# A change to a kernel

A Trainium2 kernel in raw Bass. Each change is traced through the code before it is run; then its result is given, and at the end why.

## The inputs

From the reference program:

~~~python
kernel_name = 'mk_adaln_d1_jaxref_r8_52db2d'
~~~

The reference program's inputs, by name, type and shape:

~~~text
L0_attn_x: float32 [8, 1024, 128]
L0_attn_Wq: float32 [128, 128]
L0_attn_Wk: float32 [128, 128]
L0_attn_Wv: float32 [128, 128]
L0_attn_Wbeta: float32 [128, 16]
L0_attn_b_beta: float32 [16]
L0_attn_Wo: float32 [128, 128]
L0_attn_b_o: float32 [128]
L0_attn_ln_g: float32 [128]
L0_attn_ln_b: float32 [128]
L0_ffn_ln_gamma: float32 [128]
L0_ffn_ln_beta: float32 [128]
L0_ffn_gate_w: float32 [8, 128]
L0_ffn_w1: float32 [8, 256, 128]
L0_ffn_w2: float32 [8, 128, 256]
L0_c: float32 [8, 128]
L0_wmod: float32 [128, 768]
~~~

## The kernel

This version passes the check below. Parts that the changes do not touch are left out, as marked.

~~~python
from contextlib import ExitStack
import concourse.bass as bass
from concourse import mybir
F32 = mybir.dt.float32
F32R = mybir.dt.float32r
U32 = mybir.dt.uint32
ALU = mybir.AluOpType
ACT = mybir.ActivationFunctionType
AX_X = mybir.AxisListType.X
P = 128
TILES = 4
TOK = TILES * P
# ... lines 13 to 15 left out
SPLIT = (0, 1, 3)
class Group:
# ... lines 18 to 24 left out
    def slot(self):
# ... lines 26 to 32 left out
def exists(group):
    return not isinstance(group.b, int) or group.number >= 0
def nth(group, per, n):
    return (2 * per) * group.b + (per * group.k + n)
def turn(group, by=16):
    return by * group.b + by * (group.k // 2 + 1)
def adaln_moe_kernel(nc, x, cT, wmod, wq, wk, wv, wbeta, b_beta, wo, vectors, gateT,
                     w1T, w2T, out):
    GROUPS = x.shape[0]
    BATCHES = cT.shape[1]
    HEADS = wbeta.shape[1]
    D = P // HEADS
    E = gateT.shape[1]
    assert GROUPS == 2 * BATCHES and E == 8
    with ExitStack() as ctx:
        def sb(name, shape, dt=F32):
            return ctx.enter_context(nc.sbuf_tensor(name, shape, dt))
        def psum(name, shape):
            return ctx.enter_context(nc.psum_tensor(name, shape, F32))
        def sem(name):
            return ctx.enter_context(nc.semaphore(name))
        up_ps = psum("up_ps", [P, 3, TOK])
        down_ps = psum("down_ps", [P, 2, TOK])
# ... lines 56 to 71 stand in the diff
        Q, K, V, BETA, OUT = range(5)
        wq_sb = sb("wq_sb", [P, P])
        wv_sb = sb("wv_sb", [P, P])
        wbeta_sb = sb("wbeta_sb", [P, HEADS])
        head_sums = sb("head_sums", [P, 2, HEADS])
        cols = sb("cols", [P, 6])
        half_b_beta = sb("half_b_beta", [P, 1])
# ... lines 79 to 94 left out
        scale_h = sb("scale_h", [P, BATCHES])
        rows = sb("rows", [P, BATCHES, 4, P])
        SCALE_A, SHIFT_A, SCALE_B, SHIFT_B = range(4)
        x_tm = sb("x_tm", [P, 2, TOK])
        ln1_bn = sb("ln1_bn", [P, TILES, 6])
        ln1_mv = sb("ln1_mv", [P, TILES, 2])
        ln1_ve = sb("ln1_ve", [P, TILES])
        ln1_r = sb("ln1_r", [P, TILES])
        ln1_neg = sb("ln1_neg", [P, TILES])
        ln1_nmr = sb("ln1_nmr", [P, TILES])
        n1_tm = sb("n1_tm", [P, TOK])
        h_cm = sb("h_cm", [P, TOK])
        h_hi = sb("h_hi", [P, TOK], F32R)
        h_lo = sb("h_lo", [P, TOK], F32R)
        beta_tanh = sb("beta_tanh", [P, TOK])
        beta_cm = sb("beta_cm", [P, TOK])
        vsum_cm = sb("vsum_cm", [P, TOK])
        kv_cm = sb("kv_cm", [P, TOK])
        state_cm = sb("state_cm", [P, 2, TOK])
        o_cm = sb("o_cm", [P, TOK])
        o_hi = sb("o_hi", [P, TOK], F32R)
        o_lo = sb("o_lo", [P, TOK], F32R)
        z_cm = sb("z_cm", [P, TOK])
        xb_tm = sb("xb_tm", [P, 2, TOK])
        lnz_bn = sb("lnz_bn", [P, TILES, 6])
# ... lines 120 to 125 stand in the diff
        ln2_bn = sb("ln2_bn", [P, TILES, 6])
# ... lines 127 to 132 stand in the diff
        ln3_bn = sb("ln3_bn", [P, TILES, 6])
        ln3_mv = sb("ln3_mv", [P, TILES, 2])
        ln3_ve = sb("ln3_ve", [P, TILES])
        ln3_r = sb("ln3_r", [P, TILES])
        raw_logits = sb("raw_logits", [P, TILES, E])
        scaled_logits = sb("scaled_logits", [P, TILES, E])
# ... lines 139 to 165 left out
        s_weights = {n: sem("loaded_" + n) for n in
                     ("c", "wmod", "wq", "wk", "wv", "wbeta", "wo", "cols", "gate", "w1", "w2")}
# ... lines 168 to 171 left out
        consts = sem("consts")
# ... lines 173 to 176 left out
        mod_cols_done = sem("mod_cols_done")
# ... lines 178 to 183 left out
        gate_split = sem("gate_split")
# ... lines 185 to 187 left out
        w2_hi_done = sem("w2_hi_done")
        w1_split = sem("w1_split")
        w2_split = sem("w2_split")
# ... lines 191 to 193 left out
        ln1_r_done = sem("ln1_r_done")
        ln1_neg_done = sem("ln1_neg_done")
        ln1_nmr_done = sem("ln1_nmr_done")
        n1_done = sem("n1_done")
        n1_turned = sem("n1_turned")
# ... lines 199 to 201 left out
        beta_ps_done = sem("beta_ps_done")
        v_ps_done = sem("v_ps_done")
        k_ps_done = sem("k_ps_done")
        q_ps_done = sem("q_ps_done")
        beta_tanh_done = sem("beta_tanh_done")
        vsum_done = sem("vsum_done")
        beta_done = sem("beta_done")
        kv_done = sem("kv_done")
        scan_done = sem("scan_done")
        o_done = sem("o_done")
        o_hi_done = sem("o_hi_done")
        o_lo_done = sem("o_lo_done")
        out_ps_done = sem("out_ps_done")
        z_done = sem("z_done")
        xb_done = sem("xb_done")
        z_turned = sem("z_turned")
        lnz_bn_done = sem("lnz_bn_done")
# ... lines 219 to 224 stand in the diff
        ln2_bn_done = sem("ln2_bn_done")
# ... lines 226 to 231 stand in the diff
        ln3_bn_done = sem("ln3_bn_done")
        ln3_mv_done = sem("ln3_mv_done")
        ln3_ve_done = sem("ln3_ve_done")
        ln3_r_done = sem("ln3_r_done")
        logits_ps_done = sem("logits_ps_done")
        logits_read = sem("logits_read")
# ... lines 238 to 254 left out
        comb_em_done = sem("comb_em_done")
        comb_spread = sem("comb_spread")
        h2_turned = sem("h2_turned")
# ... lines 258 to 268 left out
        out_done = sem("out_done")
        block = ctx.enter_context(nc.Block())
        def run(engine, slot):
            def step(experts, late, early):
                for s in range(E):
                    slot(s, experts, late, early)
# ... lines 275 to 286 left out
        def tile(t):
            return slice(t * P, (t + 1) * P)
        def tiles_of(rows):
            return lambda t: rows[:, tile(t)]
# ... lines 291 to 296 left out
        split_before = [sum(e < n for e in SPLIT) for n in range(E + 1)]
        NS = len(SPLIT)
        def first_of_all(g):
            return isinstance(g.b, int) and g.number == 0
        def has_next(g):
            return not (isinstance(g.b, int) and g.number + 1 >= GROUPS)
# ... lines 303 to 310 left out
        def batch_col(cols_of_batches, g):
            batch = g.batch
            return cols_of_batches[:, batch:batch + 1] if isinstance(batch, int) \
                else cols_of_batches[:, bass.ds(batch, 1)]
        def x2_of(g, first=0, width=TOK):
            start = (g.batch % 2) * (2 * TOK) + (g.slot * TOK + first)
            return x2_tm[:, start:start + width] if isinstance(start, int) else x2_tm[:, bass.ds(start, width)]
        def settle(engine):
            engine.nop(nofuse=True)
# ... lines 320 to 323 left out
        def gb_of(g):
            return batch_col(gates[:, 1, :], g)
        @block.sync
        def _(sp):
            def load_x(g):
                if exists(g - 2):
                    sp.wait_ge(n1_done, nth(g - 2, 1, 1))
                    settle(sp)
                    sp.wait_ge(xb_done, nth(g - 2, 1, 1))
                settle(sp)
                sp.dma_start(x_tm[:, g.slot, :], x[g.number]).then_inc(x_loaded[g.slot], 16)
# ... lines 335 to 344 left out
            sp.dma_start(w2[:], w2T).then_inc(s_weights["w2"], 16)
            def slot(s, experts, late, early):
                if s == 1 and early and has_next(early) and not first_of_all(early):
                    load_x(early + 1)
                if s == 0 and experts:
                    sp.wait_ge(comb_em_done, nth(experts, 1, 1))
                    settle(sp)
                    if exists(experts - 1):
                        sp.wait_ge(comb_spread, nth(experts - 1, E, E))
                        settle(sp)
# ... lines 355 to 357 left out
            def store(g):
                sp.wait_ge(out_done, nth(g, 1, 1))
                settle(sp)
                sp.dma_start(out[g.number], out_tm[:, g.slot, :]).then_inc(stored[g.slot], 16)
            run(sp, slot)
# ... lines 363 to 366 left out
        def _(pool):
            nc.gpsimd.memset(ident[:], 0.0).then_inc(ident_zero, 1)
            pool.wait_ge(ident_zero, 1)
            nc.gpsimd.affine_select(out=ident[:], in_=ident[:], compare_op=ALU.not_equal, fill=1.0, base=0,
                                    pattern=[[-1, P]], channel_multiplier=1).then_inc(consts, 1)
            nc.gpsimd.memset(minus_half[:], -0.5).then_inc(consts, 1)
# ... lines 373 to 379 stand in the diff
                nc.gpsimd.tensor_scalar(ve[:], mv[:, :, 1], 1.0, EPS, ALU.mult, ALU.add).then_inc(ve_done, 1)
                pool.wait_ge(ve_done, nth(g, 1, 1))
# ... lines 382 to 395 stand in the diff
                if e >= 4:
                    pool.wait_ge(scaled_done, nth(g, E, e - 3))
                elif exists(g - 1):
                    pool.wait_ge(scaled_done, nth(g - 1, E, e + 5))
                settle(pool)
                nc.gpsimd.partition_broadcast(comb_cm[:, e % 4, :], comb_row[0:1, e * TOK:(e + 1) * TOK], P)\
                    .then_inc(comb_spread, 1)
            def add_expert(g, e):
                pool.wait_ge(scaled_done, nth(g, E, e + 1))
                if e >= 2:
                    pool.wait_ge(sum_done, nth(g, E - 1, e - 1))
                nc.gpsimd.tensor_tensor(sum_cm[:, g.slot, :], sum_cm[:, g.slot, :], scaled_cm[:, e % 2, :], ALU.add)\
                    .then_inc(sum_done, 1)
            def slot(s, experts, late, early):
                if experts and s == 0 and exists(experts - 1):
                    add_expert(experts - 1, E - 1)
# ... lines 412 to 419 stand in the diff
                        pool.wait_ge(q_ps_done, nth(early - 1, 1, 1))
                    nc.gpsimd.tensor_tensor(h_lo[:], h_cm[:], h_hi[:].bitcast(F32), ALU.subtract)\
                        .then_inc(h_lo_done, 1)
                if experts:
                    if s == 0:
                        spread(experts, 0)
                    elif s == 1:
                        spread(experts, 1)
                        spread(experts, 2)
                    elif s < 7:
                        spread(experts, s + 1)
                    if s >= 2:
                        add_expert(experts, s - 1)
# ... lines 433 to 438 stand in the diff
                        elif first_of_all(early - 2):
                            pool.wait_ge(rows_done, BATCHES)
                        if exists(early - 2):
                            pool.wait_ge(x2_done, nth(early - 2, 1, 1))
# ... lines 443 to 450 stand in the diff
        @block.scalar
        def _(act):
            act.dma_start(cols[:, 1:6], vectors).then_inc(s_weights["cols"], 16)
# ... lines 454 to 460 stand in the diff
            def first_norm(g):
# ... lines 462 to 471 stand in the diff
                    act.wait_ge(up_done, nth(g, CHUNKS, c + 1))
                    if f == 0:
                        if e >= 2:
                            act.wait_ge(down_done, nth(g, E, e - 1))
                        elif exists(g - 1):
                            act.wait_ge(down_done, nth(g - 1, E, e + 7))
                    if e in SPLIT:
# ... lines 479 to 482 left out
            def gate_sum(g):
# ... lines 484 to 486 left out
                settle(act)
                nc.scalar.activation(gated_cm[:], sum_cm[:, g.slot, :], ACT.Copy, scale=gb_of(g))\
                    .then_inc(gated_done, 1)
            def copy_rows(b):
                act.wait_ge(rows_ps_done, b + 1)
                nc.scalar.activation(rows[:, b].rearrange("p w c -> p (w c)"), row_bank(b), ACT.Copy)\
                    .then_inc(rows_done, 1)
            def slot(s, experts, late, early):
                if late and first_of_all(late) and s < BATCHES - 1:
# ... lines 496 to 504 left out
                if experts and s == 0:
                    act.wait_ge(comb_turned, nth(experts, 1, 1))
                    if exists(experts - 1):
                        act.wait_ge(row_loaded, nth(experts - 1, 16, 16))
                    nc.scalar.activation(comb_em[:], ps2[0:E * TILES, 0:P], ACT.Copy).then_inc(comb_em_done, 1)
                if experts and s < 7:
# ... lines 511 to 517 stand in the diff
                if early:
                    if s == 0:
                        act.wait_ge(n1_turned, nth(early, 1, 1))
                        if first_of_all(early):
                            act.wait_ge(mod_cols_done, 1)
# ... lines 523 to 529 stand in the diff
                            act.wait_ge(q_ps_done, nth(early - 1, 1, 1))
                        nc.scalar.activation(h_hi[:], h_cm[:], ACT.Copy).then_inc(h_hi_done, 1)
                        if first_of_all(early):
# ... lines 533 to 538 stand in the diff
                        if exists(early - 1):
# ... lines 540 to 552 stand in the diff
                            act.wait_ge(out_ps_done, nth(early - 1, 1, 1))
                        nc.scalar.activation(o_hi[:], o_cm[:], ACT.Copy).then_inc(o_hi_done, 1)
                        if first_of_all(early):
                            copy_rows(0)
                if late:
                    if s == 4:
                        act.wait_ge(h2_turned, nth(late, 1, 1))
                        if exists(late - 2):
                            act.wait_ge(up_done, nth(late - 2, CHUNKS, CHUNKS))
                        nc.scalar.activation(h2_hi[:, late.slot, :], ps2[:], ACT.Copy).then_inc(h2_hi_done, 1)
                    if s == 6:
# ... lines 564 to 566 left out
                        nc.scalar.activation(exp_tanh[:], below[:], ACT.Tanh, scale=0.5 / 2 ** EXP_SQUARINGS)\
                            .then_inc(exp_tanh_done, 1)
            first_norm(Group(0, 0))
            run(act, slot)
            gate_sum(Group(BATCHES - 1, 1))
        @block.vector
        def _(dve):
            done = [0]
            def then(ins):
                done[0] += 1
                ins.then_inc(setup_step, 1)
                dve.wait_ge(setup_step, done[0])
            def first_stats(g):
                dve.wait_ge(x_loaded[g.slot], turn(g))
                stats(g, tiles_of(x_tm[:, g.slot, :]), ln1_bn, ln1_bn_done, ln1_mv, ln1_mv_done, ln1_nmr_done)
            def stats(g, src, bn, bn_done, mv, mv_done, mv_used):
                settle(dve)
                for t in range(TILES):
                    ins = nc.vector.bn_stats(bn[:, t, :], src(t))
                ins.then_inc(bn_done, 1)
                dve.wait_ge(bn_done, nth(g, 1, 1))
                if exists(g - 1):
                    dve.wait_ge(mv_used, nth(g - 1, 1, 1))
                settle(dve)
                for t in range(TILES):
                    ins = nc.vector.bn_aggr(mv[:, t, :], bn[:, t, :])
                ins.then_inc(mv_done, 1)
            first_stats(Group(0, 0))
            dve.wait_ge(silu_tanh_done, 1)
            then(nc.vector.tensor_scalar(c_sig[:], c_tanh[:], 0.5, 0.5, ALU.mult, ALU.add))
            nc.vector.tensor_tensor(silu_c[:], c_sb[:], c_sig[:], ALU.mult).then_inc(silu_done, 1)
            dve.wait_ge(s_weights["cols"], 32)
            nc.vector.tensor_scalar(half_b_beta[:], cols[:, 0:1], 0.5, None, ALU.mult).then_inc(half_b_beta_done, 1)
# ... lines 600 to 604 left out
            nc.vector.tensor_copy(by_head(attn_w[:, BETA, :]), repeated(wbeta_sb[:]))
            dve.wait_ge(s_weights["wv"], 16)
            nc.vector.tensor_reduce(head_sums[:, 0, :], by_head(wv_sb[:]), AX_X, ALU.add)
            dve.wait_ge(mods_ps_done, 1)
            nc.vector.tensor_copy(mods[:, 0, :], ps0[:, 0:BATCHES])
            nc.vector.tensor_scalar(scale_h[:], ps0[:, BATCHES:2 * BATCHES], 1.0, None, ALU.add)\
                .then_inc(mod_cols_done, 1)
            dve.wait_ge(s_weights["wq"], 16)
            then(nc.vector.tensor_reduce(head_sums[:, 1, :], by_head(wq_sb[:]), AX_X, ALU.add))
            nc.vector.tensor_copy(by_head(attn_w[:, V, :]), repeated(head_sums[:, 0, :]))
# ... lines 615 to 618 left out
            nc.vector.tensor_tensor(attn_lo[:], attn_w[:], attn_hi[:].bitcast(F32), ALU.subtract)\
                .then_inc(attn_split, 1)
            dve.wait_ge(mods_ps_done, 2)
            then(nc.vector.tensor_copy(mods[:, 2:].rearrange("p j b -> p (j b)"), ps2[:, 2 * BATCHES:6 * BATCHES]))
            gagb = mods[:, 2:6:3, :]
            then(nc.vector.tensor_scalar(sign[:], gagb, 0.0, 2.0, ALU.is_ge, ALU.mult))
            then(nc.vector.tensor_scalar(sign[:], sign[:], -1.0, None, ALU.add))
            then(nc.vector.tensor_tensor(size[:], gagb, sign[:], ALU.mult))
            nc.vector.scalar_tensor_tensor(out=gates[:], in0=size[:], scalar=GATE_FLOOR, in1=sign[:],
                                           op0=ALU.max, op1=ALU.mult).then_inc(gates_done, 1)
            nc.vector.tensor_scalar(row_cols[:, :, SCALE_B], mods[:, 4, :], 1.0, None, ALU.add)
            nc.vector.tensor_copy(row_cols[:, :, SHIFT_B], mods[:, 3, :])
            dve.wait_ge(gates_done, 1)
            nc.vector.tensor_scalar(row_cols[:, :, SCALE_A], gates[:, 0, :], cols[:, 4:5], None, ALU.mult)
            nc.vector.tensor_scalar(row_cols[:, :, SHIFT_A], gates[:, 0, :], cols[:, 5:6], None, ALU.mult)\
# ... lines 634 to 645 stand in the diff
                if e == 0:
                    if exists(g - 2):
                        dve.wait_ge(gated_done, nth(g - 2, 1, 1))
                    dst = sum_cm[:, g.slot, :]
                else:
                    if e >= 3:
# ... lines 652 to 654 left out
                    dst = scaled_cm[:, e % 2, :]
                nc.vector.tensor_tensor(dst, down_ps[:, e % 2, :], comb_cm[:, e % 4, :], ALU.mult)\
                    .then_inc(scaled_done, 1)
            def gelu_low(g, e):
                dve.wait_ge(gelu_done, nth(g, CHUNKS, 2 * e + 2))
                dve.wait_ge(gelu_hi_done, nth(g, 2 * NS, 2 * split_before[e] + 2))
                nc.vector.tensor_tensor(gelu_lo[:, e % 2], gelu_cm[:, e % 2], gelu_hi[:, e % 2].bitcast(F32),
                                        ALU.subtract).then_inc(gelu_lo_done, 1)
            def add_residual(g):
                dve.wait_ge(gated_turned, nth(g, 1, 1))
                if exists(g - 2):
                    dve.wait_ge(stored[g.slot], turn(g - 2))
                nc.vector.tensor_tensor(out_tm[:, g.slot, :], ps0[:], x2_of(g), ALU.add)\
# ... lines 668 to 678 stand in the diff
                    dve.wait_ge(beta_done, nth(early, 1, 1))
                    dve.wait_ge(kv_done, nth(early, 1, 1))
                    if exists(early - 2):
                        dve.wait_ge(o_done, nth(early - 2, 1, 1))
                    start = 0.0 if early.slot == 0 else state_cm[:, 0, TOK - 1:TOK]
                    nc.vector.tensor_tensor_scan(state_cm[:, early.slot, :], beta_cm[:], kv_cm[:], start,
                                                 ALU.mult, ALU.add).then_inc(scan_done, 1)
                    dve.wait_ge(scan_done, nth(early, 1, 1))
# ... lines 687 to 689 left out
                    nc.vector.tensor_tensor(o_cm[:], ps0[:], state_cm[:, early.slot, :], ALU.mult)\
                        .then_inc(o_done, 1)
                if s == 5:
                    dve.wait_ge(o_hi_done, nth(early, 1, 1))
                    nc.vector.tensor_tensor(o_lo[:], o_cm[:], o_hi[:].bitcast(F32), ALU.subtract)\
                        .then_inc(o_lo_done, 1)
                if s == 2 and first_of_all(early):
# ... lines 697 to 723 stand in the diff
                        dve.wait_ge(rows_done, 1)
                    elif first_of_all(late - 1):
                        dve.wait_ge(rows_done, BATCHES)
                    nc.vector.tensor_tensor(by_tile(nza_tm[:]), by_tile(nz_tm[:]), row_of(SCALE_A, late, TILES),
                                            ALU.mult).then_inc(nza_done, 1)
                    dve.wait_ge(nza_done, nth(late, 1, 1))
                    dve.wait_ge(xb_done, nth(late, 1, 1))
                    nc.vector.tensor_tensor(x2_of(late), nza_tm[:], xb_tm[:, late.slot, :], ALU.add)\
# ... lines 732 to 741 stand in the diff
                    dve.wait_ge(n2c_done, nth(late, 1, 1))
                    if exists(late - 1):
                        dve.wait_ge(h2_turned, nth(late - 1, 1, 1))
                    nc.vector.tensor_tensor(by_tile(h2_tm[:]), by_tile(n2c_tm[:]), row_of(SHIFT_B, late, TILES),
                                            ALU.add).then_inc(h2_done, 1)
                    dve.wait_ge(h2_done, nth(late, 1, 1))
                    stats(late, tiles_of(h2_tm), ln3_bn, ln3_bn_done, ln3_mv, ln3_mv_done, ln3_ve_done)
                if s == 6:
                    dve.wait_ge(logits_ps_done, nth(late, 1, 1))
                    dve.wait_ge(ln3_r_done, nth(late, 1, 1))
                    nc.vector.tensor_reduce(raw_logits[:], ps2[:, 0:2 * TILES * E]
                                            .rearrange("p (t w e) -> p t e w", w=2, e=E), AX_X, ALU.add)\
                        .then_inc(logits_read, 1)
                    dve.wait_ge(logits_read, nth(late, 1, 1))
                    nc.vector.tensor_tensor(scaled_logits[:], raw_logits[:],
                                            ln3_r[:].rearrange("p (t o) -> p t o", o=1).broadcast_to([P, TILES, E]),
                                            ALU.mult).then_inc(logits_scaled, 1)
                    dve.wait_ge(logits_scaled, nth(late, 1, 1))
                    nc.vector.tensor_tensor(logits[:], scaled_logits[:],
                                            gate_bias[:].rearrange("p (o e) -> p o e", o=1)
                                            .broadcast_to([P, TILES, E]), ALU.add).then_inc(logits_done, 1)
                    dve.wait_ge(logits_done, nth(late, 1, 1))
                    settle(dve)
                    for t in range(TILES):
                        ins = nc.vector.max(top[:, t, :], logits[:, t, :])
                    ins.then_inc(top_done, 1)
                    dve.wait_ge(top_done, nth(late, 1, 1))
                    nc.vector.tensor_tensor(below[:], logits[:], top[:, :, 0:1].broadcast_to([P, TILES, E]),
                                            ALU.subtract).then_inc(below_done, 1)
                    for t in range(TILES):
                        ins = nc.vector.max_index(top_ids[:, t, :], top[:, t, :], logits[:, t, :])
                    ins.then_inc(top_ids_done, 1)
# ... lines 774 to 779 left out
                    nc.vector.tensor_scalar(exp_den[:], exp_tanh[:], -1.0, 1.0, ALU.mult, ALU.add).then_inc(den_done, 1)
                    dve.wait_ge(is_top_done, nth(late, 1, 1))
                    nc.vector.tensor_tensor(chosen[:], is_first[:], is_second[:], ALU.add).then_inc(chosen_done, 1)
# ... lines 783 to 787 left out
                    nc.vector.scalar_tensor_tensor(out=powers[:, 0], in0=exp_tanh[:], scalar=1.0, in1=exp_rec[:],
                                                   op0=ALU.add, op1=ALU.mult).then_inc(root_done, 1)
                if s == 7:
                    dve.wait_ge(squared, nth(late, EXP_SQUARINGS, EXP_SQUARINGS))
                    dve.wait_ge(chosen_done, nth(late, 1, 1))
                    nc.vector.tensor_reduce(exp_sum[:], powers[:, EXP_SQUARINGS], AX_X, ALU.add)\
                        .then_inc(exp_sum_done, 1)
                    nc.vector.tensor_tensor(exp_chosen[:], powers[:, EXP_SQUARINGS], chosen[:], ALU.mult)\
                        .then_inc(exp_chosen_done, 1)
                    dve.wait_ge(exp_sum_done, nth(late, 1, 1))
                    nc.vector.reciprocal(exp_sum_rec[:], exp_sum[:]).then_inc(exp_sum_rec_done, 1)
                    dve.wait_ge(exp_sum_rec_done, nth(late, 1, 1))
                    dve.wait_ge(exp_chosen_done, nth(late, 1, 1))
                    if exists(late - 1):
                        dve.wait_ge(comb_turned, nth(late - 1, 1, 1))
                    nc.vector.tensor_tensor(comb_tm[:].rearrange("p e t -> p t e"), exp_chosen[:],
# ... lines 804 to 829 stand in the diff
                    gelu_low(late, 0)
            run(dve, slot)
            scale_expert(Group(BATCHES - 1, 1), E - 1)
            add_residual(Group(BATCHES - 1, 1))
        @block.tensor
        def _(pe):
            pe.wait_ge(s_weights["wmod"], 16)
            pe.wait_ge(silu_done, 1)
            for n in range(6):
                ins = nc.tensor.matmul((ps0 if n < 2 else ps2)[:, n * BATCHES:(n + 1) * BATCHES], wmod_sb[:, n * P:(n + 1) * P], silu_c[:],
                                       start=True, stop=True)
                if n in (1, 5):
                    ins.then_inc(mods_ps_done, 1)
            def product(dst, w_hi, w_lo, x_hi, x_lo):
                nc.tensor.matmul(dst, w_hi, x_hi, start=True, stop=False)
                nc.tensor.matmul(dst, w_lo, x_hi, start=False, stop=False)
                return nc.tensor.matmul(dst, w_hi, x_lo, start=False, stop=True)
            def turn_tiles(dst, src):
                for t in range(TILES):
                    ins = nc.tensor.transpose(dst[:, tile(t)], src[:, tile(t)], ident[:])
                return ins
            def project(dst, which, x_hi, x_lo):
                return product(dst, attn_hi[:, which, :], attn_lo[:, which, :], x_hi[:], x_lo[:])
            def up(g, e):
# ... lines 854 to 856 left out
                for f in range(2):
# ... lines 858 to 862 left out
                    product(up_ps[:, UP_BANK[c], :], w1_hi[:, w], w1_lo[:, w],
                            h2_hi[:, g.slot, :], h2_lo[:, g.slot, :]).then_inc(up_done, 1)
            def down(g, e):
# ... lines 866 to 869 left out
                dst = down_ps[:, e % 2, :]
                if e in SPLIT:
                    for f in range(2):
                        pe.wait_ge(gelu_hi_done, nth(g, 2 * NS, 2 * split_before[e] + f + 1))
                        nc.tensor.matmul(dst, w2_hi[:, e, f, :], gelu_hi[:, e % 2, f, :], start=f == 0, stop=False)
                        nc.tensor.matmul(dst, w2_lo[:, e, f, :], gelu_hi[:, e % 2, f, :], start=False, stop=False)
                    pe.wait_ge(gelu_lo_done, nth(g, NS, split_before[e] + 1))
                    for f in range(2):
                        ins = nc.tensor.matmul(dst, w2_hi[:, e, f, :], gelu_lo[:, e % 2, f, :], start=False,
                                               stop=f == 1)
                else:
                    for f in range(2):
                        pe.wait_ge(gelu_done, nth(g, CHUNKS, 2 * e + f + 1))
                        ins = nc.tensor.matmul(dst, w2[:, e, f, :], gelu_cm[:, e % 2, f, :], start=f == 0, stop=f == 1)
                ins.then_inc(down_done, 1)
            def turn_gated(g):
                pe.wait_ge(gated_done, nth(g, 1, 1))
                turn_tiles(ps0, gated_cm).then_inc(gated_turned, 1)
            def make_rows(b):
# ... lines 889 to 892 left out
                for j in range(4):
                    ins = nc.tensor.matmul(row_bank(b)[:, j * P:(j + 1) * P],
                                           row_cols[:, b, j:j + 1].broadcast_to([P, P]), ident[:],
                                           start=True, stop=True)
                ins.then_inc(rows_ps_done, 1)
            def slot(s, experts, late, early):
                if late and first_of_all(late) and s < BATCHES - 1:
# ... lines 900 to 902 left out
                if s == 0 and experts:
                    pe.wait_ge(comb_done, nth(experts, 1, 1))
                    nc.tensor.transpose(ps2[0:E * TILES, 0:P], comb_tm[:].rearrange("p e t -> p (e t)"), ident[:])\
                        .then_inc(comb_turned, 1)
                if s == 6 and late:
                    if not exists(late - 1):
                        pe.wait_ge(gate_split, 1)
                    pe.wait_ge(h2_lo_done, nth(late, 1, 1))
                    for t in range(TILES):
                        both = ps2[:, 2 * t * E:2 * (t + 1) * E]
                        nc.tensor.matmul(both, h2_hi[:, late.slot, tile(t)],
                                         gate_split_w[:].rearrange("p w e -> p (w e)"), start=True, stop=False)
                        ins = nc.tensor.matmul(both[:, 0:E], h2_lo[:, late.slot, tile(t)], gate_split_w[:, 0, :],
                                               start=False, stop=True)
                    ins.then_inc(logits_ps_done, 1)
                if s == 7 and late:
                    if not exists(late - 1):
                        pe.wait_ge(w1_split, 1)
# ... lines 921 to 939 stand in the diff
                            pe.wait_ge(o_done, nth(early, 1, 1))
                        turn_gated(experts - 1)
                    if early:
                        pe.wait_ge(o_hi_done, nth(early, 1, 1))
                        pe.wait_ge(o_lo_done, nth(early, 1, 1))
                        pe.wait_ge(kv_done, nth(early, 1, 1))
                        project(ps1[:], OUT, o_hi, o_lo).then_inc(out_ps_done, 1)
                if experts:
                    if s == 0 and not exists(experts - 1):
# ... lines 949 to 963 stand in the diff
                    pe.wait_ge(vsum_done, nth(early, 1, 1))
                    project(ps0[:], Q, h_hi, h_lo).then_inc(q_ps_done, 1)
                    if first_of_all(early):
                        make_rows(0)
                        pe.wait_ge(gate_gamma_done, 1)
                        nc.tensor.matmul(ps2[:, 0:E], mean_w[:], gate_gamma[:], start=True, stop=True)
                        nc.tensor.matmul(ps2[:, E:2 * E], cols[:, 3:4].broadcast_to([P, P]), gate[:],
                                         start=True, stop=True).then_inc(gate_ps_done, 1)
            run(pe, slot)
# ... lines 973 to 981 left out
    B, S, C = x.shape
    groups = B * S // TOK
    E, F, _ = a("ffn_w1").shape
# ... lines 985 to 1004 left out
~~~

## The check

Each version is built for the chip and then run in the instruction-level simulator with its race detector on. The run must end, and the outputs must be finite and agree with the reference within bounds. A version can fail by a data race, a semaphore race, a deadlock, NaN or inf, wrong values, a read of memory that it has not written, or a refusal by the build. The simulator fills memory that was never written with NaN and refuses most reads of bytes that still belong to an earlier tile.

## Change 1, to the kernel above

~~~diff
--- before.py
+++ after.py
@@ -56,16 +56,18 @@
         ps0 = psum("ps0", [P, TOK])
         ps1 = psum("ps1", [P, TOK])
         ps2 = psum("ps2", [P, TOK])
+        W2_SPLIT = max(SPLIT) + 1
         ident = sb("ident", [P, P])
         minus_half = sb("minus_half", [P, TILES])
+        half = sb("half", [P, 1])
         table_warm = sb("table_warm", [P, TILES])
         expert_ids = sb("expert_ids", [P, TILES, E])
         w1 = sb("w1", [P, E * 256])
         w1_hi = sb("w1_hi", [P, E * 256], F32R)
         w1_lo = sb("w1_lo", [P, E * 256], F32R)
         w2 = sb("w2", [P, E, 2, P])
-        w2_hi = sb("w2_hi", [P, E, 2, P], F32R)
-        w2_lo = sb("w2_lo", [P, E, 2, P], F32R)
+        w2_hi = sb("w2_hi", [P, W2_SPLIT, 2, P], F32R)
+        w2_lo = sb("w2_lo", [P, W2_SPLIT, 2, P], F32R)
         attn_w = sb("attn_w", [P, 5, P])
         attn_hi = sb("attn_hi", [P, 5, P], F32R)
         attn_lo = sb("attn_lo", [P, 5, P], F32R)
@@ -120,6 +122,8 @@
         lnz_mv = sb("lnz_mv", [P, TILES, 2])
         lnz_ve = sb("lnz_ve", [P, TILES])
         lnz_r = sb("lnz_r", [P, TILES])
+        lnz_neg = sb("lnz_neg", [P, TILES])
+        lnz_nmr = sb("lnz_nmr", [P, TILES])
         nz_tm = sb("nz_tm", [P, TOK])
         nza_tm = sb("nza_tm", [P, TOK])
         x2_tm = sb("x2_tm", [P, 4 * TOK])
@@ -127,6 +131,8 @@
         ln2_mv = sb("ln2_mv", [P, TILES, 2])
         ln2_ve = sb("ln2_ve", [P, TILES])
         ln2_r = sb("ln2_r", [P, TILES])
+        ln2_neg = sb("ln2_neg", [P, TILES])
+        ln2_nmr = sb("ln2_nmr", [P, TILES])
         n2_tm = sb("n2_tm", [P, TOK])
         n2c_tm = sb("n2c_tm", [P, TOK])
         h2_tm = sb("h2_tm", [P, TOK])
@@ -219,6 +225,8 @@
         lnz_mv_done = sem("lnz_mv_done")
         lnz_ve_done = sem("lnz_ve_done")
         lnz_r_done = sem("lnz_r_done")
+        lnz_neg_done = sem("lnz_neg_done")
+        lnz_nmr_done = sem("lnz_nmr_done")
         nz_done = sem("nz_done")
         nza_done = sem("nza_done")
         x2_done = sem("x2_done")
@@ -226,6 +234,8 @@
         ln2_mv_done = sem("ln2_mv_done")
         ln2_ve_done = sem("ln2_ve_done")
         ln2_r_done = sem("ln2_r_done")
+        ln2_neg_done = sem("ln2_neg_done")
+        ln2_nmr_done = sem("ln2_nmr_done")
         n2_done = sem("n2_done")
         n2c_done = sem("n2c_done")
         h2_done = sem("h2_done")
@@ -373,7 +383,8 @@
             nc.gpsimd.iota(expert_ids[:], pattern=[[0, TILES], [1, E]], base=0, channel_multiplier=0,
                            allow_small_or_imprecise_dtypes=True).then_inc(consts, 1)
             nc.gpsimd.memset(mean_w[:], 1.0 / P).then_inc(consts, 1)
-            pool.wait_ge(consts, 4)
+            nc.gpsimd.memset(half[:], 0.5).then_inc(consts, 1)
+            pool.wait_ge(consts, 5)
             def rstd(g, mv, mv_done, ve, ve_done, r, r_done, r_used):
                 pool.wait_ge(mv_done, nth(g, 1, 1))
                 settle(pool)
@@ -382,14 +393,15 @@
                 if exists(g - 1):
                     pool.wait_ge(r_used, nth(g - 1, 1, 1))
                 nc.gpsimd.tensor_tensor(r[:], ve[:], minus_half[:], ALU.pow).then_inc(r_done, 1)
+            def shift(g, mv, neg, neg_done, r, r_done, nmr, nmr_done):
+                nc.gpsimd.tensor_scalar(neg[:], mv[:, :, 0], -1.0, 0.0, ALU.mult, ALU.add).then_inc(neg_done, 1)
+                pool.wait_ge(neg_done, nth(g, 1, 1))
+                settle(pool)
+                pool.wait_ge(r_done, nth(g, 1, 1))
+                nc.gpsimd.tensor_tensor(nmr[:], neg[:], r[:], ALU.mult).then_inc(nmr_done, 1)
             def ln1_scales(g):
                 rstd(g, ln1_mv, ln1_mv_done, ln1_ve, ln1_ve_done, ln1_r, ln1_r_done, n1_done)
-                nc.gpsimd.tensor_scalar(ln1_neg[:], ln1_mv[:, :, 0], -1.0, 0.0, ALU.mult, ALU.add)\
-                    .then_inc(ln1_neg_done, 1)
-                pool.wait_ge(ln1_neg_done, nth(g, 1, 1))
-                settle(pool)
-                pool.wait_ge(ln1_r_done, nth(g, 1, 1))
-                nc.gpsimd.tensor_tensor(ln1_nmr[:], ln1_neg[:], ln1_r[:], ALU.mult).then_inc(ln1_nmr_done, 1)
+                shift(g, ln1_mv, ln1_neg, ln1_neg_done, ln1_r, ln1_r_done, ln1_nmr, ln1_nmr_done)
             def spread(g, e):
                 if e == 0:
                     pool.wait_ge(row_loaded, nth(g, 16, 16))
@@ -412,8 +424,10 @@
                 if late:
                     if s == 0:
                         rstd(late, lnz_mv, lnz_mv_done, lnz_ve, lnz_ve_done, lnz_r, lnz_r_done, nz_done)
+                        shift(late, lnz_mv, lnz_neg, lnz_neg_done, lnz_r, lnz_r_done, lnz_nmr, lnz_nmr_done)
                     if s == 2:
                         rstd(late, ln2_mv, ln2_mv_done, ln2_ve, ln2_ve_done, ln2_r, ln2_r_done, n2_done)
+                        shift(late, ln2_mv, ln2_neg, ln2_neg_done, ln2_r, ln2_r_done, ln2_nmr, ln2_nmr_done)
                 if early and s == 1:
                     pool.wait_ge(h_hi_done, nth(early, 1, 1))
                     if exists(early - 1):
@@ -433,6 +447,8 @@
                 if late and s == 4:
                     rstd(late, ln3_mv, ln3_mv_done, ln3_ve, ln3_ve_done, ln3_r, ln3_r_done, logits_scaled)
                 if early:
+                    if s == 4 and has_next(early):
+                        ln1_scales(early + 1)
                     if s == (7 if first_of_all(early) else 5):
                         if first_of_all(early):
                             pool.wait_ge(rows_done, 1)
@@ -443,8 +459,10 @@
                         settle(pool)
                         nc.gpsimd.tensor_tensor(by_tile(xb_tm[:, early.slot, :]), by_tile(x_tm[:, early.slot, :]),
                                                 row_of(SHIFT_A, early, TILES), ALU.add).then_inc(xb_done, 1)
-                    if s == 6 and has_next(early):
-                        ln1_scales(early + 1)
+                    if s == 5 and first_of_all(early):
+                        pool.wait_ge(w2_hi_done, 1)
+                        nc.gpsimd.tensor_tensor(w2_lo[:], w2[:, 0:W2_SPLIT], w2_hi[:].bitcast(F32), ALU.subtract)\
+                            .then_inc(w2_split, 1)
             ln1_scales(Group(0, 0))
             run(pool, slot)
             add_expert(Group(BATCHES - 1, 1), E - 1)
@@ -454,7 +472,7 @@
             act.dma_start(cols[:, 0:1], b_beta.rearrange("(h o) -> h o", o=1).broadcast_to([HEADS, D]))\
                 .then_inc(s_weights["cols"], 16)
             act.dma_start(gate[:], gateT).then_inc(s_weights["gate"], 16)
-            act.wait_ge(consts, 4)
+            act.wait_ge(consts, 5)
             nc.scalar.activation(table_warm[:], minus_half[:], ACT.Gelu)
             act.wait_ge(s_weights["c"], 16)
             nc.scalar.activation(c_tanh[:], c_sb[:], ACT.Tanh, scale=0.5).then_inc(silu_tanh_done, 1)
@@ -462,10 +480,12 @@
                 act.wait_ge(ln1_nmr_done, nth(g, 1, 1))
                 if exists(g - 1):
                     act.wait_ge(n1_turned, nth(g - 1, 1, 1))
+                normalize(n1_tm, tiles_of(x_tm[:, g.slot, :]), ln1_r, ln1_nmr, n1_done)
+            def normalize(dst, src, r, nmr, done):
                 for t in range(TILES):
-                    ins = nc.scalar.activation(n1_tm[:, tile(t)], x_tm[:, g.slot, tile(t)], ACT.Identity,
-                                               scale=ln1_r[:, t:t + 1], bias=ln1_nmr[:, t:t + 1])
-                ins.then_inc(n1_done, 1)
+                    ins = nc.scalar.activation(dst[:, tile(t)], src(t), ACT.Identity, scale=r[:, t:t + 1],
+                                               bias=nmr[:, t:t + 1])
+                ins.then_inc(done, 1)
             def gelu(g, e):
                 for f in range(2):
                     c = 2 * e + f
@@ -511,7 +531,18 @@
                     gelu(experts, s + 1)
                 if s == 7 and late:
                     gelu(late, 0)
-                if early and s == 7 and has_next(early):
+                if late and s == 1:
+                    act.wait_ge(lnz_nmr_done, nth(late, 1, 1))
+                    if exists(late - 1):
+                        act.wait_ge(nza_done, nth(late - 1, 1, 1))
+                    normalize(nz_tm, tiles_of(ps1), lnz_r, lnz_nmr, nz_done)
+                if late and s == 3:
+                    act.wait_ge(ln2_nmr_done, nth(late, 1, 1))
+                    if exists(late - 1):
+                        act.wait_ge(n2c_done, nth(late - 1, 1, 1))
+                    settle(act)
+                    normalize(n2_tm, lambda t: x2_of(late, t * P, P), ln2_r, ln2_nmr, n2_done)
+                if early and s == 6 and has_next(early):
                     first_norm(early + 1)
                 if s == 5 and experts and exists(experts - 1):
                     gate_sum(experts - 1)
@@ -523,7 +554,7 @@
                         if exists(early - 1):
                             act.wait_ge(z_done, nth(early - 1, 1, 1))
                         settle(act)
-                        nc.scalar.activation(h_cm[:], ps1[:], ACT.Identity, scale=batch_col(scale_h[:], early),
+                        nc.scalar.activation(h_cm[:], ps0[:], ACT.Identity, scale=batch_col(scale_h[:], early),
                                              bias=batch_col(mods[:, 0, :], early)).then_inc(h_done, 1)
                         act.wait_ge(h_done, nth(early, 1, 1))
                         if exists(early - 1):
@@ -533,6 +564,10 @@
                             act.wait_ge(s_weights["w1"], 16)
                             nc.scalar.activation(w1_hi[:], w1[:], ACT.Copy).then_inc(w1_hi_done, 1)
                     if s == 2:
+                        act.wait_ge(v_ps_done, nth(early, 1, 1))
+                        if exists(early - 1):
+                            act.wait_ge(kv_done, nth(early - 1, 1, 1))
+                        nc.scalar.activation(vsum_cm[:], ps0[:], ACT.Copy).then_inc(vsum_done, 1)
                         act.wait_ge(beta_ps_done, nth(early, 1, 1))
                         if first_of_all(early):
                             act.wait_ge(half_b_beta_done, 1)
@@ -540,13 +575,14 @@
                             act.wait_ge(beta_done, nth(early - 1, 1, 1))
                         nc.scalar.activation(beta_tanh[:], ps1[:], ACT.Tanh, scale=0.5, bias=half_b_beta[:])\
                             .then_inc(beta_tanh_done, 1)
-                        act.wait_ge(v_ps_done, nth(early, 1, 1))
+                        act.wait_ge(beta_tanh_done, nth(early, 1, 1))
                         if exists(early - 1):
-                            act.wait_ge(kv_done, nth(early - 1, 1, 1))
-                        nc.scalar.activation(vsum_cm[:], ps0[:], ACT.Copy).then_inc(vsum_done, 1)
+                            act.wait_ge(scan_done, nth(early - 1, 1, 1))
+                        nc.scalar.activation(beta_cm[:], beta_tanh[:], ACT.Identity, scale=0.5, bias=half[:])\
+                            .then_inc(beta_done, 1)
                         if first_of_all(early):
                             act.wait_ge(s_weights["w2"], 16)
-                            nc.scalar.activation(w2_hi[:], w2[:], ACT.Copy).then_inc(w2_hi_done, 1)
+                            nc.scalar.activation(w2_hi[:], w2[:, 0:W2_SPLIT], ACT.Copy).then_inc(w2_hi_done, 1)
                     if s == 5:
                         act.wait_ge(o_done, nth(early, 1, 1))
                         if exists(early - 1):
@@ -634,12 +670,7 @@
                 .then_inc(row_cols_done, 1)
             dve.wait_ge(s_weights["gate"], 16)
             nc.vector.tensor_scalar(gate_gamma[:], gate[:], cols[:, 2:3], None, ALU.mult).then_inc(gate_gamma_done, 1)
-            dve.wait_ge(consts, 4)
-            def normalize(dst, src, mv, r, n_done):
-                for t in range(TILES):
-                    ins = nc.vector.tensor_scalar(dst[:, tile(t)], src(t), mv[:, t, 0:1], r[:, t:t + 1],
-                                                  ALU.subtract, ALU.mult)
-                ins.then_inc(n_done, 1)
+            dve.wait_ge(consts, 5)
             def scale_expert(g, e):
                 dve.wait_ge(down_done, nth(g, E, e + 1))
                 dve.wait_ge(comb_spread, nth(g, E, e + 1))
@@ -668,11 +699,6 @@
                     .then_inc(out_done, 1)
             def early_work(s, early):
                 if s == 4:
-                    dve.wait_ge(beta_tanh_done, nth(early, 1, 1))
-                    if exists(early - 1):
-                        dve.wait_ge(scan_done, nth(early - 1, 1, 1))
-                    nc.vector.tensor_scalar(beta_cm[:], beta_tanh[:], 0.5, 0.5, ALU.mult, ALU.add)\
-                        .then_inc(beta_done, 1)
                     dve.wait_ge(k_ps_done, nth(early, 1, 1))
                     dve.wait_ge(vsum_done, nth(early, 1, 1))
                     nc.vector.tensor_tensor(kv_cm[:], ps1[:], vsum_cm[:], ALU.mult).then_inc(kv_done, 1)
@@ -697,27 +723,23 @@
                     dve.wait_ge(w1_hi_done, 1)
                     nc.vector.tensor_tensor(w1_lo[:], w1[:], w1_hi[:].bitcast(F32), ALU.subtract)\
                         .then_inc(w1_split, 1)
-                if s == 6 and first_of_all(early):
+                if s == 7:
+                    dve.wait_ge(out_ps_done, nth(early, 1, 1))
+                    if exists(early - 1):
+                        dve.wait_ge(z_turned, nth(early - 1, 1, 1))
+                    nc.vector.scalar_tensor_tensor(out=z_cm[:], in0=ps1[:], scalar=cols[:, 1:2], in1=h_cm[:],
+                                                   op0=ALU.add, op1=ALU.add).then_inc(z_done, 1)
+                if s == 7 and first_of_all(early):
                     dve.wait_ge(gate_ps_done, 1)
                     then(nc.vector.tensor_tensor(gate_mid[:], gate_gamma[:], ps2[:, 0:E], ALU.subtract))
                     nc.vector.tensor_copy(gate_bias[:], ps2[:, E:2 * E])
                     then(nc.vector.tensor_copy(gate_split_w[:, 0, :], gate_mid[:]))
                     nc.vector.tensor_tensor(gate_split_w[:, 1, :], gate_mid[:], gate_split_w[:, 0, :].bitcast(F32),
                                             ALU.subtract).then_inc(gate_split, 1)
-                if s == 7 and first_of_all(early):
-                    dve.wait_ge(w2_hi_done, 1)
-                    nc.vector.tensor_tensor(w2_lo[:], w2[:], w2_hi[:].bitcast(F32), ALU.subtract)\
-                        .then_inc(w2_split, 1)
-                if s == 7:
-                    dve.wait_ge(out_ps_done, nth(early, 1, 1))
-                    if exists(early - 1):
-                        dve.wait_ge(z_turned, nth(early - 1, 1, 1))
-                    nc.vector.scalar_tensor_tensor(out=z_cm[:], in0=ps1[:], scalar=cols[:, 1:2], in1=h_cm[:],
-                                                   op0=ALU.add, op1=ALU.add).then_inc(z_done, 1)
             def late_work(s, late):
                 if s == 0:
                     dve.wait_ge(z_turned, nth(late, 1, 1))
-                    stats(late, tiles_of(ps0), lnz_bn, lnz_bn_done, lnz_mv, lnz_mv_done, nz_done)
+                    stats(late, tiles_of(ps1), lnz_bn, lnz_bn_done, lnz_mv, lnz_mv_done, lnz_nmr_done)
                 if s == 1:
                     dve.wait_ge(nz_done, nth(late, 1, 1))
                     if not exists(late - 1):
@@ -732,10 +754,8 @@
                         .then_inc(x2_done, 1)
                 if s == 2:
                     dve.wait_ge(x2_done, nth(late, 1, 1))
-                    stats(late, lambda t: x2_of(late, t * P, P), ln2_bn, ln2_bn_done, ln2_mv, ln2_mv_done, n2_done)
+                    stats(late, lambda t: x2_of(late, t * P, P), ln2_bn, ln2_bn_done, ln2_mv, ln2_mv_done, ln2_nmr_done)
                 if s == 3:
-                    dve.wait_ge(ln2_r_done, nth(late, 1, 1))
-                    normalize(n2_tm, lambda t: x2_of(late, t * P, P), ln2_mv, ln2_r, n2_done)
                     dve.wait_ge(n2_done, nth(late, 1, 1))
                     nc.vector.tensor_tensor(by_tile(n2c_tm[:]), by_tile(n2_tm[:]), row_of(SCALE_B, late, TILES),
                                             ALU.mult).then_inc(n2c_done, 1)
@@ -804,26 +824,23 @@
                                             exp_sum_rec[:].rearrange("p (t o) -> p t o", o=1)
                                             .broadcast_to([P, TILES, E]), ALU.mult).then_inc(comb_done, 1)
             def slot(s, experts, late, early):
-                if s == 5 and late:
+                if s == (4 if late and first_of_all(late) else 5) and late:
                     dve.wait_ge(h2_hi_done, nth(late, 1, 1))
                     nc.vector.tensor_tensor(h2_lo[:, late.slot, :], ps2[:], h2_hi[:, late.slot, :].bitcast(F32),
                                             ALU.subtract).then_inc(h2_lo_done, 1)
-                if s == 1 and late:
-                    dve.wait_ge(lnz_r_done, nth(late, 1, 1))
-                    normalize(nz_tm, tiles_of(ps0), lnz_mv, lnz_r, nz_done)
                 if experts:
                     if s:
                         scale_expert(experts, s - 1)
                     elif exists(experts - 1):
                         scale_expert(experts - 1, E - 1)
-                if early and s == 6 and has_next(early):
+                if early and s == 3 and has_next(early):
                     first_stats(early + 1)
                 if late:
                     late_work(s, late)
+                if early:
+                    early_work(s, early)
                 if s == 7 and experts and exists(experts - 1):
                     add_residual(experts - 1)
-                if early:
-                    early_work(s, early)
                 if experts and s < 7 and s + 1 in SPLIT:
                     gelu_low(experts, s + 1)
                 if late and s == 7 and 0 in SPLIT:
@@ -921,19 +938,15 @@
                     up(late, 0)
                 if s == 0 and late:
                     pe.wait_ge(z_done, nth(late, 1, 1))
-                    turn_tiles(ps0, z_cm).then_inc(z_turned, 1)
+                    turn_tiles(ps1, z_cm).then_inc(z_turned, 1)
                 if s == 0 and early:
                     pe.wait_ge(n1_done, nth(early, 1, 1))
                     if not exists(early - 1):
-                        pe.wait_ge(consts, 4)
-                    turn_tiles(ps1, n1_tm).then_inc(n1_turned, 1)
-                if s == 4 and late:
-                    pe.wait_ge(h2_done, nth(late, 1, 1))
-                    if exists(late - 1):
-                        pe.wait_ge(comb_em_done, nth(late - 1, 1, 1))
-                    else:
-                        pe.wait_ge(gate_split, 1)
-                    turn_tiles(ps2, h2_tm).then_inc(h2_turned, 1)
+                        pe.wait_ge(consts, 5)
+                        pe.wait_ge(mod_cols_done, 1)
+                    if experts and exists(experts - 2):
+                        pe.wait_ge(out_done, nth(experts - 2, 1, 1))
+                    turn_tiles(ps0, n1_tm).then_inc(n1_turned, 1)
                 if s == 6:
                     if experts and exists(experts - 1):
                         if early:
@@ -949,15 +962,22 @@
                         pe.wait_ge(w2_split, 1)
                         pe.wait_ge(rows_done, BATCHES)
                     down(experts, s)
+                if s == 4 and late:
+                    pe.wait_ge(h2_done, nth(late, 1, 1))
+                    if exists(late - 1):
+                        pe.wait_ge(comb_em_done, nth(late - 1, 1, 1))
+                    else:
+                        pe.wait_ge(gate_split, 1)
+                    turn_tiles(ps2, h2_tm).then_inc(h2_turned, 1)
                 if s == 2 and early:
                     if not exists(early - 1):
                         pe.wait_ge(attn_split, 1)
                     pe.wait_ge(h_hi_done, nth(early, 1, 1))
                     pe.wait_ge(h_lo_done, nth(early, 1, 1))
-                    project(ps1[:], BETA, h_hi, h_lo).then_inc(beta_ps_done, 1)
+                    project(ps0[:], V, h_hi, h_lo).then_inc(v_ps_done, 1)
                     if late:
                         pe.wait_ge(nz_done, nth(late, 1, 1))
-                    project(ps0[:], V, h_hi, h_lo).then_inc(v_ps_done, 1)
+                    project(ps1[:], BETA, h_hi, h_lo).then_inc(beta_ps_done, 1)
                 if s == 3 and early:
                     pe.wait_ge(beta_tanh_done, nth(early, 1, 1))
                     project(ps1[:], K, h_hi, h_lo).then_inc(k_ps_done, 1)
~~~

### Trace

1. Hunks in order.
- `w2_hi`, `w2_lo` shrink to `W2_SPLIT` = 4 experts. New `half`, `lnz_neg`, `lnz_nmr`, `ln2_neg`, `ln2_nmr`, and four semaphores.
- Pool: `half` memset, `consts` reaches 5; `shift` factored out and added for lnz and ln2; `ln1_scales(early + 1)` moves from s=6 to s=4; `w2_lo` moves here from Vector, at s=5.
- Scalar: `normalize` for ln1, lnz (s=1, from ps1) and ln2 (s=3); `first_norm` moves from s=7 to s=6; h reads ps0; the V copy precedes the tanh; `beta_cm` is made here.
- Vector: `normalize`, `beta_cm`, `w2_lo` removed; `first_stats` at s=3; gate block at s=7; lnz stats read ps1; new `mv_used` semaphores; h2_lo at s=4 for the first late group; `early_work` now precedes `add_residual`.
- Tensor: z turns into ps1, n1 into ps0 with new waits; h2 turn after `down`; V before BETA.

2. Space and shapes. `w2_hi` and `w2_lo` each fall from 8*2*128*4 = 8192 to 4096 bytes per partition, and the additions are tens of bytes. SPLIT is (0, 1, 3), so `w2_hi[:, e]` in `down` reaches index 3 of 4. Both `w2[:, 0:W2_SPLIT]` operands have shape [P, 4, 2, P], as does the output. Pool's operands are in SBUF.

3. `consts`: affine_select, the `minus_half` memset, iota, the `mean_w` memset and the `half` memset make 5. All printed waits say 5. Scalar waits for 5 before anything, so `bias=half[:]` reads written memory.

4. Is `nmr` complete, and are its inputs safe? `shift` writes `neg`, waits `neg_done`, waits `r_done`, then writes `nmr`. Scalar waits for `lnz_nmr_done`, which therefore covers `lnz_r` as well. For group g, `rstd` waits `nz_done` of g-1 before writing `r`, and the `nmr` write follows that wait, so Scalar's old reads are over. `neg` of g is written after `mv_done` of g, and `bn_aggr` of g waited `lnz_nmr_done` of g-1. That wait also covers the old reads of `mv` and `ve`. The same chain holds for ln2 with `n2_done` and `ln2_nmr_done`.

5. ps0 at s=0. Who last used it? With early = g: Q of g-1 was read by `o_cm`; Tensor waits `z_done` of late = g-1, which lies behind out_ps, o_hi and `o_done`. If the preceding step turned gated data, that group was its experts - 1, now experts - 2, and Tensor waits `out_done` for exactly it. With experts = 1, experts - 2 is missing, and the preceding step had experts = 0 and turned nothing. In the very first step ps0 holds mods; the new `mod_cols_done` wait follows both Vector reads.

6. ps1. z turns after `z_done`, Vector's read of ps1. Stats read ps1, then Scalar normalises from it, then `nz_done`. V goes to ps0, whose reader `h_cm` is behind `h_hi_done`; BETA goes to ps1 only after `nz_done`. K waits `beta_tanh_done`, OUT waits `kv_done`. Q into ps0 waits `vsum_done`. No two engines meet in a bank here.

7. Does swapping `add_residual` behind `early_work` lose an order? Formerly `z_done` followed the residual read of ps0. Where early exists, the explicit `out_done` now replaces it. In the closing steps early is absent and `turn_gated(experts - 1)` at s=6 writes ps0. Its previous reader is the residual of experts - 2, at s=7 of the preceding step. `turn_gated` waits `gated_done` of experts - 1. Its Scalar copy needs the full sum; its sum wait falls in omitted lines. Independently, penultimate-step Tensor has waited `h2_done` at s=4, a later Vector instruction. In the last step with late absent, the final expert sum uses `scale_expert(experts - 1, 7)` at s=0, again after the residual. The Trainium skill calls the Vector queue strict FIFO in its PSUM page, and step 0's mods copy is covered by a later Vector instruction's increment in the same manner. Closed, less directly than the others.

8. Buffers written by Scalar now. `nz_tm` waits `nza_done` of late-1, `n2_tm` waits `n2c_done` of late-1. `vsum_cm` waits `kv_done` of early-1; `beta_tanh` waits the earlier `beta_done`; `beta_cm` waits own `beta_tanh_done` and `scan_done` of early-1. Vector's scan still waits `beta_done`. x2 read by Scalar is behind `ln2_nmr_done`, which follows `x2_done`.

9. Earlier ln1. Vector at s=3 needs x of early+1; sync loads it at s=1 after `n1_done` and `xb_done` of early-1, both from the preceding step. The first such load is in omitted lines. Pool at s=4 waits its mv and `n1_done` of early, already done. Scalar at s=6 waits `ln1_nmr_done` and `n1_turned` of early, set at s=0.

10. Can the new orders cycle? Middle step: Pool s=0 needs Vector's last `scaled_done` (s=0) and then stats, which need z turned (Tensor s=0). Tensor's waits there on `comb_done`, `z_done`, `n1_done` and `out_done` come from the preceding step. Scalar s=1 waits Pool s=0; Vector s=1 waits Scalar s=1; Pool s=2 waits Vector s=2; Scalar s=3 waits Pool s=2; Vector s=3 waits Scalar s=3. Tensor s=4 runs `down` first, which needs GELU 4, issued by Scalar at s=3 ahead of the ln2 normalise. Then h2 turns after Vector s=3, and Scalar s=4 follows. No cycle.

11. First late group: Vector at s=4 waits `h2_hi_done`, from Scalar s=4, from Tensor s=4. That needs `h2_done` (Vector s=3) and `gate_split`, which Vector gave at s=7 of the preceding step. Experts is absent, so no expert work stands between. Later groups keep s=5.

12. `w2_lo` on Pool: at s=5 it waits `w2_hi_done`, given by Scalar at s=2 after the w2 load wait. Pool's rows wait for the first group is at s=7, after Scalar's s=5 copy, so it is not ahead. Tensor still waits `w2_split` once. The gate block at s=7 reads ps2, next written by Tensor after `gate_split`.

13. Values: x*r + (-mean*r) equals (x - mean)*r apart from rounding, and 0.5*tanh + 0.5 is unchanged. Scalar's per-partition scale and bias are legal operands.

14. The riskiest new access is the n1 transpose into ps0 against the residual read; `pe.wait_ge(out_done, nth(experts - 2, 1, 1))` closes it, and the early-less steps are closed by later Vector increments. The forecast is a pass, with residual doubt from omitted lines and that indirect order.

Verdict before the run: it passes the check (chance of passing: 83 in 100).

### Result

The version passed the check.

## Why change 1 passed

A near version failed with a data race:

~~~text
PsumBankConflict: PSUM bank conflict (core 0): PE WRITE(ps0) and the earlier DVE READ(ps0) both use PSUM bank 5, partitions 0-31, and nothing orders them: the earlier instruction is DVE instruction #15 and engine PE is only synchronized with DVE instructions through #10.
Prior Instruction I-2081 : DVE TensorScalarPtr out=[dt.float32@scale_h_set:[[8, 128], [1, 8]]] in=[dt.float32@ps0_set+8:[[512, 128], [1, 8]], 1] op0=AluOpType.add reverse0=False op1=AluOpType.bypass reverse1=False apply_transpose=False is_tensor_scalar_addr=False is_scalar_tensor_tensor=False is_tensor_tensor_scan=False negate_second_output=False  update:S[mod_cols_done]++1
[cut]
~~~

From that version to this one:

~~~diff
--- before.py
+++ after.py
@@ -944,4 +944,5 @@
                     if not exists(early - 1):
                         pe.wait_ge(consts, 5)
+                        pe.wait_ge(mod_cols_done, 1)
                     if experts and exists(experts - 2):
                         pe.wait_ge(out_done, nth(experts - 2, 1, 1))
~~~

The change moves the first n1 transpose from ps1 to ps0: `turn_tiles(ps0, n1_tm)`. During setup, ps0 holds the first two groups of modulation columns. Vector reads them with `nc.vector.tensor_copy(mods[:, 0, :], ps0[:, 0:BATCHES])` and with the `tensor_scalar` into `scale_h`, whose completion increments `mod_cols_done`. For the first group, `z_done` and `out_done` give no order, since there is no late group and no experts group yet.

The near version lacks only `pe.wait_ge(mod_cols_done, 1)`. Its message names exactly this pair: a PE write of ps0 against DVE instruction #15, the `scale_h` read, with PE synchronized only through #10. The printed instruction carries `S[mod_cols_done]++1`, so the added wait covers it. Vector's earlier copy stands ahead of it in the strict FIFO queue that the Trainium skill describes in its PSUM page. Before the change, ps0 was first reused by the V projection of the first group at s=2. That was behind `h_hi_done`, which Scalar gives only after its own wait for `mod_cols_done`.

The deciding rule comes from the message and agrees with the skill's PSUM page: two engines' accesses to one bank and quadrant must be ordered. In later steps `pe.wait_ge(out_done, nth(experts - 2, 1, 1))` guards the residual's read of ps0.

On a chip. No chip run of this version is shown, and a pass in the simulator leaves that open.

The trace in hindsight. The forecast was right. Step 5 decided it: it found the setup reads of ps0 and named the `mod_cols_done` wait. Step 14 ranked the residual read as riskiest, while the near run broke at the setup read.
Step 3, "Scalar waits for 5 before anything", is false: three `act.dma_start` lines come first; the wait precedes its first activation.
Step 9, "both from the preceding step", is false for `n1_done`: group early-1 is normalised at s=6 two steps back, or before the run for group 0. The load stays safe.
Step 12's "next written by Tensor after `gate_split`" rests on the unprinted `row_bank`; steps 7 and 9 name left-out lines. The pass settles these doubts for the checker only.

To carry over. When a change moves a PSUM result to another bank, list that bank's readers during setup as well as in the steady loop, and find a wait on the writing engine that covers the last of them on the first trip.
